# A change to a kernel

A Trainium2 kernel in raw Bass. Each change is traced through the code before it is run; then its result is given, and at the end why.

## The inputs

From the reference program:

~~~python
kernel_name = 'mk_vit_tower_d1_tok_img1024_r4_171a2c'
~~~

The reference program's inputs, by name, type and shape:

~~~text
x: float32 [64, 3, 112, 112]
L0_tok_W: float32 [768, 256]
L0_tok_b: float32 [256]
L0_attn_w_qkv: float32 [256, 768]
L0_attn_w_proj: float32 [256, 256]
L0_attn_b_proj: float32 [256]
L0_ffn_Wr: float32 [8, 256]
L0_ffn_Wqkv: float32 [8, 256, 384]
L0_ffn_Wo: float32 [8, 128, 256]
~~~

## The kernel

This version passes the check below. Parts that the changes do not touch are left out, as marked.

~~~python
from contextlib import ExitStack
import concourse.bass as bass
from concourse import mybir
F32 = mybir.dt.float32
F32R = mybir.dt.float32r
ALU = mybir.AluOpType
ACT = mybir.ActivationFunctionType
AX = mybir.AxisListType.X
P = 128
T = 49
TP = 64
IMGS = 2
PAIRS = 32
D = 256
DC = D // P
KC = 768 // P
PATCH_COLS = IMGS * T
HEADS, HD = 16, 16
HC = HEADS // 2
SC = HC * T
EPS = 1e-5
E, HP, SLOTS = 8, 128, 6
ROT = 32
PS = IMGS * SLOTS
NS = PAIRS * PS
GROUP = 8
GS = GROUP * PS
NG = PAIRS // GROUP
QUAD = 4
NQ = PAIRS // QUAD
NEG = -1.0e30
C_ID = 0
C_COS = C_ID + P
C_SIN = C_COS + HD
C_CAUSAL = C_SIN + HD
C_HEAD = C_CAUSAL + T
C_ROT = C_HEAD + HC
C_MASKF = C_ROT + P
C_SLOT = C_MASKF + GS
C_END = C_SLOT + SLOTS
def view(tile, p0, n, off, dims, dtype=None):
    base = tile[p0:p0 + n, bass.ds(off, 1)] if not isinstance(off, int) else tile[p0:p0 + n, off:off + 1]
    if dtype is not None:
        base = base.bitcast(dtype)
    return bass.AP(tensor=base.tensor, offset=base.offset, ap=[list(base.ap[0])] + [list(d) for d in dims])
def wait(eng, sem, value):
    if isinstance(value, int) and value <= 0:
        return
    eng.wait_ge(sem, value)
def pair_loads(u, j):
    return (u // 2 + 1) * 16 if isinstance(u, int) else (u - j) * 8 + 16
def three_passes(w, x):
    return ((w[0], x[0]), (w[1], x[0]), (w[0], x[1]))
def exists(u, n):
    return not isinstance(u, int) or 0 <= u < n
# ... lines 56 to 63 left out
def build_attention(nc, io, h_all, logits, consts):
    with ExitStack() as ctx:
        def sb(name, cols, dtype=F32):
            return ctx.enter_context(nc.sbuf_tensor(name, [P, cols], dtype))
        def parts(name, cols):
            return sb(name + "_hi", cols, F32R), sb(name + "_lo", cols, F32R)
        def sem(name):
            return ctx.enter_context(nc.semaphore(name))
# ... lines 72 to 75 left out
        xnT_parts = parts("xnT", D)
# ... lines 77 to 84 left out
        xn2T = sb("xn2T", D)
# ... lines 86 to 90 left out
        scores = sb("scores", HEADS * T)
        probs = [sb(f"probs{j}", HEADS * TP) for j in range(2)]
# ... lines 93 to 96 left out
        row_max = sb("row_max", HEADS)
        row_sum = sb("row_sum", HEADS)
        row_inv = sb("row_inv", HEADS)
# ... lines 100 to 109 left out
        def bank(name):
            return ctx.enter_context(nc.psum_tensor(name, [P, 512], F32))
        p_h = bank("p_h")
        p_xT = bank("p_xT")
# ... lines 114 to 116 left out
        p_s = ctx.enter_context(nc.psum_tensor("p_s", [P, 1024], F32))
# ... lines 118 to 121 left out
        s_store = [sem(f"s_store{j}") for j in range(2)]
        pe_h, pe_xT, pe_qk, pe_v, pe_qkT, pe_s, pe_pT, pe_av, pe_proj, pe_x2T, pe_lg = (
            sem(n) for n in ("pe_h", "pe_xT", "pe_qk", "pe_v", "pe_qkT", "pe_s", "pe_pT", "pe_av", "pe_proj",
                             "pe_x2T", "pe_lg"))
        act_whi, act_phi, dve_wlo, dve_xlo, pool_plo, pool_bias = (
            sem(n) for n in ("act_whi", "act_phi", "dve_wlo", "dve_xlo", "pool_plo", "pool_bias"))
        act_xT, act_exp, act_v, act_pT, act_av, act_x2T, act_qkT, act_lg, act_vb = (
            sem(n) for n in ("act_xT", "act_exp", "act_v", "act_pT", "act_av", "act_x2T", "act_qkT", "act_lg",
                             "act_vb"))
        dve_mask, dve_max, dve_shift, dve_rope, dve_rot, dve_xn2, dve_xn, dve_sum, dve_inv = (
            sem(n) for n in ("dve_mask", "dve_max", "dve_shift", "dve_rope", "dve_rot", "dve_xn2", "dve_xn", "dve_sum",
                             "dve_inv"))
        dve_res, dve_st2, dve_mom2, dve_h, dve_st, dve_mom = (
            sem(n) for n in ("dve_res", "dve_st2", "dve_mom2", "dve_h", "dve_st", "dve_mom"))
        pool_kb, pool_norm, pool_rstd, pool_rstd2, dve_eps, dve_eps2 = (
            sem(n) for n in ("pool_kb", "pool_norm", "pool_rstd", "pool_rstd2", "dve_eps", "dve_eps2"))
        N_ZERO = 8
        LOOP = (-2, 6, 30, PAIRS + 3)
        block = ctx.enter_context(nc.Block())
        @block.sync
        def _(sp):
            def load_patches(u, j):
                wait(sp, pool_plo, u - 1)
                sp.dma_start(patches[j][:], io["patchesT"][u]).then_inc(s_pat[j], 16)
            load_patches(0, 0)
            sp.dma_start(w_tok[:].rearrange("p (c n) -> p c n", c=KC),
                         io["L0_tok_W"].rearrange("(c p) n -> p c n", p=P)).then_inc(s_wtok, 16)
            load_patches(1, 1)
            sp.dma_start(b_tok[:], io["L0_tok_b"].partition_broadcast(P)).then_inc(s_w, 16)
            sp.dma_start(consts[:], io["consts"]).then_inc(s_w, 16)
            sp.dma_start(w_qkv[:].rearrange("p (c n) -> p c n", c=DC),
                         io["L0_attn_w_qkv"].rearrange("(c p) n -> p c n", p=P)).then_inc(s_wq, 16)
            sp.dma_start(w_proj[:].rearrange("p (c n) -> p c n", c=DC),
                         io["L0_attn_w_proj"].rearrange("(c p) n -> p c n", p=P)).then_inc(s_wqkv, 16)
            sp.dma_start(b_proj[:], io["L0_attn_b_proj"].partition_broadcast(P)).then_inc(s_wqkv, 16)
            sp.dma_start(w_router[:], io["routerT"]).then_inc(s_wqkv, 16)
            def step(t, j):
                if exists(t - 3, PAIRS):
                    wait(sp, dve_xn2, t - 2)
                    sp.dma_start(io["xn2_dram"][t - 3], xn2[1 - j][:]).then_inc(s_store[1 - j], 16)
                if exists(t + 4, PAIRS):
                    load_patches(t + 4, j)
            run_steps(sp, step, -2, 6, 28, PAIRS + 3)
            for j in range(2):
                sp.wait_ge(s_store[j], 16 * PAIRS // 2)
        @block.tensor
        def _(pe):
            ident = consts[:, C_ID:C_ID + P]
            pe.wait_ge(s_zero, N_ZERO)
            def min_pair(n):
                return min(n, PAIRS) if isinstance(n, int) else n
            def embed(u, j):
# ... lines 174 to 176 left out
                wait(pe, dve_res, u - 4)
                for n, (w, x) in enumerate(three_passes(w_tok_parts, patch_parts[j])):
                    for c in range(KC):
                        last = nc.tensor.matmul(p_h[:, 0:D], x[:, c * P:(c + 1) * P], w[:, c * D:(c + 1) * D],
                                                start=n == 0 and c == 0, stop=n == 2 and c == KC - 1)
                last.then_inc(pe_h, 1)
            def transpose_rows(src, sem_done):
                for c in range(DC):
                    last = nc.tensor.transpose(p_xT[:, c * P:(c + 1) * P], src[:, c * P:(c + 1) * P], ident)
                last.then_inc(sem_done, 1)
            def first_rows(u, j):
                wait(pe, dve_xn, u + 1)
                wait(pe, act_lg, u - 3)
                transpose_rows(xn[j], pe_xT)
            def qkv(u):
                wait(pe, act_xT, u + 1)
                wait(pe, dve_rope, 2 * u)
                for n, (w, x) in enumerate(three_passes(w_qkv_parts, xnT_parts)):
                    if n == 2:
                        wait(pe, dve_xlo, u + 1)
                    for c in range(DC):
                        last = nc.tensor.matmul(p_qk[:], x[:, c * P:(c + 1) * P],
                                                w[:, c * 3 * D:c * 3 * D + 2 * D],
                                                start=n == 0 and c == 0, stop=n == 2 and c == DC - 1)
                last.then_inc(pe_qk, 1)
                wait(pe, act_av, u - 2)
                for n, (w, x) in enumerate(three_passes(w_qkv_parts, xnT_parts)):
                    for c in range(DC):
                        last = nc.tensor.matmul(p_v[:, 0:D], x[:, c * P:(c + 1) * P],
                                                w[:, c * 3 * D + 2 * D:(c + 1) * 3 * D],
                                                start=n == 0 and c == 0, stop=n == 2 and c == DC - 1)
                last.then_inc(pe_v, 1)
            def transpose_probs(u, j):
                wait(pe, pool_norm, u + 1)
                wait(pe, act_pT, 2 * u)
                wait(pe, act_qkT, min_pair(u + 2))
                for half, dst in enumerate((p_pT, p_mix)):
                    for g in range(4):
                        head = 2 * (4 * half + g)
                        last = nc.tensor.transpose(dst[:, g * P:(g + 1) * P],
                                                   probs[j][:, head * TP:(head + 2) * TP], ident)
                    last.then_inc(pe_pT, 1)
            def attend(u):
                wait(pe, act_vb, 4 * (u + 1))
                wait(pe, act_v, min_pair(u + 3))
                for half in range(2):
                    wait(pe, act_pT, 2 * u + half + 1)
                    for b in range(IMGS):
                        for g in range(4):
                            col = D + half * P + b * TP
                            vb = (b * HC + 4 * half + g) * 2 * HD
                            last = nc.tensor.matmul(
                                p_v[32 * g:32 * (g + 1), col:col + TP], v_blocks[:, vb:vb + 2 * HD],
                                probsT[:, (4 * half + g) * P + b * TP:(4 * half + g) * P + (b + 1) * TP],
                                start=True, stop=True)
                last.then_inc(pe_av, 1)
            def second_rows(u, j):
                wait(pe, dve_xn2, u + 1)
                wait(pe, dve_xlo, min_pair(u + 4))
                wait(pe, act_lg, u)
                transpose_rows(xn2[j], pe_x2T)
            def project(u):
                wait(pe, act_av, u + 1)
                wait(pe, dve_h, min_pair(u + 5))
                for c in range(DC):
                    last = nc.tensor.matmul(p_h[:, D:2 * D], attnT[:, c * P:(c + 1) * P],
                                            w_proj[:, c * D:(c + 1) * D], start=c == 0, stop=c == DC - 1)
                last.then_inc(pe_proj, 1)
            def route(u):
                wait(pe, act_x2T, u + 1)
                for c in range(DC):
                    last = nc.tensor.matmul(p_xT[:, D:D + E], xn2T[:, c * P:(c + 1) * P],
                                            w_router[:, c * E:(c + 1) * E], start=c == 0, stop=c == DC - 1)
                last.then_inc(pe_lg, 1)
            def transpose_qk(u):
                wait(pe, dve_rot, u + 1)
                wait(pe, act_pT, 2 * (u - 1))
                for c in range(4):
                    last = nc.tensor.transpose(p_mix[:, c * P:(c + 1) * P], qk_rot[:, c * P:(c + 1) * P], ident)
                last.then_inc(pe_qkT, 1)
            def score(u):
                wait(pe, act_qkT, u + 1)
                wait(pe, dve_mask, u)
                for c in range(DC):
                    wait(pe, pool_kb, 2 * u + c + 1)
                    for b in range(IMGS):
                        last = nc.tensor.matmul(p_s[b * TP:(b + 1) * TP, c * 512:c * 512 + SC],
                                                qkT[:, c * P + b * TP:c * P + (b + 1) * TP],
                                                k_blocks[:, (c * IMGS + b) * SC:(c * IMGS + b + 1) * SC],
                                                start=True, stop=True)
                    last.then_inc(pe_s, 1)
            def step(t, j):
                if exists(t, PAIRS):
                    first_rows(t, j)
                if exists(t - 3, PAIRS):
                    project(t - 3)
                if exists(t, PAIRS):
                    if isinstance(t, int) and t == 0:
                        pe.wait_ge(act_whi, 2)
                        pe.wait_ge(dve_wlo, 2)
                        pe.wait_ge(s_wqkv, 16 * 3)
                    qkv(t)
                if exists(t - 2, PAIRS):
                    transpose_probs(t - 2, j)
                if exists(t - 1, PAIRS):
                    score(t - 1)
                if exists(t - 2, PAIRS):
                    attend(t - 2)
                if exists(t, PAIRS):
                    transpose_qk(t)
                if exists(t - 3, PAIRS):
                    second_rows(t - 3, 1 - j)
                if exists(t + 2, PAIRS):
                    embed(t + 2, j)
                if exists(t - 3, PAIRS):
                    route(t - 3)
# ... lines 293 to 297 left out
        def _(act):
            def patches_high(u, j):
                wait(act, s_pat[j], pair_loads(u, j))
                wait(act, pe_h, u - 1)
                nc.scalar.copy(view(patch_parts[j][0], 0, P, 0, [[P, KC], [TP, IMGS], [1, T]]),
                               view(patches[j], 0, P, 0, [[PATCH_COLS, KC], [T, IMGS], [1, T]])
                               ).then_inc(act_phi, 1)
            def step(t, j):
                if exists(t, PAIRS):
                    wait(act, pe_xT, t + 1)
                    wait(act, pe_v, t)
                    wait(act, dve_xlo, t)
                    nc.scalar.copy(xnT_parts[0][:], p_xT[:, 0:D]).then_inc(act_xT, 1)
                if exists(t + 3, PAIRS) and not (isinstance(t, int) and t < -1):
                    patches_high(t + 3, 1 - j)
                if exists(t, PAIRS):
                    wait(act, pe_v, t + 1)
                    nc.scalar.copy(v_rows[j][:], p_v[:, 0:D]).then_inc(act_v, 1)
                if exists(t - 2, PAIRS):
                    for half, src in enumerate((p_pT, p_mix)):
                        wait(act, pe_pT, 2 * (t - 2) + half + 1)
                        nc.scalar.copy(probsT[:, half * 512:(half + 1) * 512], src[:]).then_inc(act_pT, 1)
                    wait(act, pe_av, t - 1)
                    nc.scalar.copy(attnT[:], p_v[:, D:2 * D]).then_inc(act_av, 1)
                if exists(t, PAIRS):
                    wait(act, pe_qkT, t + 1)
                    wait(act, pool_kb, 2 * t)
                    nc.scalar.copy(qkT[:], p_mix[:]).then_inc(act_qkT, 1)
                if exists(t - 3, PAIRS):
                    wait(act, pe_x2T, t - 2)
                    nc.scalar.copy(xn2T[:], p_xT[:, 0:D]).then_inc(act_x2T, 1)
                if exists(t - 1, PAIRS):
                    wait(act, act_v, t)
                    wait(act, pe_av, t - 1)
                    for half in range(2):
                        for b in range(IMGS):
                            nc.scalar.copy(
                                view(v_blocks, TP * half, TP, b * HC * 2 * HD + half * HD, [[2 * HD, HC], [1, HD]]),
                                view(v_rows[1 - j], TP * b, TP, half * HD, [[2 * HD, HC], [1, HD]]),
                            ).then_inc(act_vb, 1)
                    wait(act, dve_shift, t)
                    wait(act, pe_pT, 2 * (t - 2))
                    nc.scalar.activation(view(probs[1 - j], 0, P, 0, [[TP, HEADS], [1, T]]),
                                         view(scores, 0, P, 0, [[T, HEADS], [1, T]]),
                                         ACT.Exp, scale=float(HD) ** -0.5).then_inc(act_exp, 1)
                if exists(t - 3, PAIRS):
                    wait(act, pe_lg, t - 2)
                    nc.scalar.copy(logits[:, bass.ds((t - 3) * E, E)], p_xT[:, D:D + E]).then_inc(act_lg, 1)
            act.wait_ge(s_zero, N_ZERO)
            patches_high(0, 0)
            act.wait_ge(s_wtok, 16)
            nc.scalar.copy(w_tok_parts[0][:], w_tok[:]).then_inc(act_whi, 1)
            patches_high(1, 1)
            act.wait_ge(s_wq, 16)
            nc.scalar.copy(w_qkv_parts[0][:], w_qkv[:]).then_inc(act_whi, 1)
            run_steps(act, step, -2, 6, 28, PAIRS + 3)
        @block.vector
        def _(dve):
            def softmax_shift(u):
                wait(dve, pe_s, 2 * (u + 1))
                wait(dve, act_exp, u)
                nc.vector.tensor_tensor(view(scores, 0, P, 0, [[SC, DC], [T, HC], [1, T]]),
                                        view(p_s, 0, P, 0, [[512, DC], [T, HC], [1, T]]),
                                        view(consts, 0, P, C_CAUSAL, [[0, DC], [0, HC], [1, T]]),
                                        ALU.add).then_inc(dve_mask, 1)
                wait(dve, dve_mask, u + 1)
                nc.vector.tensor_reduce(row_max[:], view(scores, 0, P, 0, [[T, HEADS], [1, T]]), AX,
                                        ALU.max).then_inc(dve_max, 1)
                wait(dve, dve_max, u + 1)
                s3 = view(scores, 0, P, 0, [[T, HEADS], [1, T]])
                nc.vector.tensor_tensor(s3, s3, view(row_max, 0, P, 0, [[1, HEADS], [0, T]]),
                                        ALU.subtract).then_inc(dve_shift, 1)
            def rope_cos(u):
                wait(dve, pe_qk, u + 1)
                nc.vector.tensor_tensor(view(qk_cos, 0, P, 0, [[HD, 2 * HEADS], [1, HD]]),
                                        view(p_qk, 0, P, 0, [[HD, 2 * HEADS], [1, HD]]),
                                        view(consts, 0, P, C_COS, [[0, 2 * HEADS], [1, HD]]),
                                        ALU.mult).then_inc(dve_rope, 1)
            def rope_sin(u):
                half = HD // 2
                nc.vector.tensor_tensor(view(qk_sin, 0, P, 0, [[HD, 2 * HEADS], [half, 2], [1, half]]),
                                        view(p_qk, 0, P, half, [[HD, 2 * HEADS], [-half, 2], [1, half]]),
                                        view(consts, 0, P, C_SIN, [[0, 2 * HEADS], [half, 2], [1, half]]),
                                        ALU.mult).then_inc(dve_rope, 1)
            def add_eps(u, mom, ve, s_mom, s_eps, s_used):
                wait(dve, s_mom, u + 1)
                wait(dve, s_used, u)
                nc.vector.tensor_scalar(ve[:], mom[:, 1:2], EPS, None, ALU.add).then_inc(s_eps, 1)
            def rope_add(u):
                wait(dve, dve_rope, 2 * (u + 1))
                wait(dve, pe_qkT, u)
                nc.vector.tensor_tensor(qk_rot[:], qk_cos[:], qk_sin[:], ALU.add).then_inc(dve_rot, 1)
            def fence(col):
                nc.vector.memset(fences[:, col:col + 1], 0.0)
            def normalise(u, dst, mom, rs, done):
                nc.vector.tensor_scalar(dst[:], h_all[:, bass.ds(u * D, D)], mom[:, 0:1], rs[:, 0:1],
                                        ALU.subtract, ALU.mult).then_inc(done, 1)
            def step(t, j):
                if exists(t, PAIRS):
                    wait(dve, act_xT, t + 1)
                    wait(dve, pe_v, t)
                    nc.vector.tensor_tensor(xnT_parts[1][:], p_xT[:, 0:D], xnT_parts[0][:].bitcast(F32),
                                            ALU.subtract).then_inc(dve_xlo, 1)
                if exists(t - 3, PAIRS):
                    h_rest = h_all[:, bass.ds((t - 3) * D, D)]
                    wait(dve, pe_proj, t - 2)
                    wait(dve, pool_bias, t - 2)
                    nc.vector.tensor_tensor(h_rest, p_h[:, D:2 * D], h_rest, ALU.add).then_inc(dve_res, 1)
                    wait(dve, dve_res, t - 2)
                    fence(0)
                    nc.vector.bn_stats(stats2[:], h_rest).then_inc(dve_st2, 1)
                if exists(t, PAIRS):
                    rope_cos(t)
                if exists(t - 3, PAIRS):
                    wait(dve, dve_st2, t - 2)
                    fence(1)
                    nc.vector.bn_aggr(moments2[:], stats2[:]).then_inc(dve_mom2, 1)
                if exists(t, PAIRS):
                    rope_sin(t)
                if exists(t - 3, PAIRS):
                    add_eps(t - 3, moments2, var_eps2, dve_mom2, dve_eps2, pool_rstd2)
                if exists(t, PAIRS):
                    rope_add(t)
                if exists(t - 3, PAIRS):
                    wait(dve, pool_rstd2, t - 2)
                    wait(dve, pe_x2T, t - 4)
                    wait(dve, s_store[1 - j], stored(t - 5, j))
                    normalise(t - 3, xn2[1 - j], moments2, rstd2, dve_xn2)
                if exists(t - 1, PAIRS):
                    softmax_shift(t - 1)
                if exists(t + 1, PAIRS):
                    wait(dve, pool_rstd, t + 2)
                    wait(dve, pe_xT, t)
                    normalise(t + 1, xn[1 - j], moments, rstd, dve_xn)
                if exists(t + 2, PAIRS):
                    h_rows = h_all[:, bass.ds((t + 2) * D, D)]
                    wait(dve, pe_h, t + 3)
                    nc.vector.tensor_tensor(h_rows, p_h[:, 0:D], b_tok[:], ALU.add).then_inc(dve_h, 1)
                if exists(t - 1, PAIRS):
                    wait(dve, act_exp, t)
                    nc.vector.tensor_reduce(row_sum[:], view(probs[1 - j], 0, P, 0, [[TP, HEADS], [1, T]]), AX,
                                            ALU.add).then_inc(dve_sum, 1)
                if exists(t - 1, PAIRS):
                    wait(dve, dve_sum, t)
                    wait(dve, pool_norm, t - 1)
                    nc.vector.reciprocal(row_inv[:], row_sum[:]).then_inc(dve_inv, 1)
                if exists(t + 2, PAIRS):
                    wait(dve, dve_h, t + 3)
                    fence(2)
                    nc.vector.bn_stats(stats[:], h_rows).then_inc(dve_st, 1)
                    wait(dve, dve_st, t + 3)
                    fence(3)
                    nc.vector.bn_aggr(moments[:], stats[:]).then_inc(dve_mom, 1)
                    add_eps(t + 2, moments, var_eps, dve_mom, dve_eps, pool_rstd)
            def stored(u, j):
                if isinstance(u, int):
                    return (u // 2 + 1) * 16 if u >= 0 else 0
                return (u - (1 - j)) * 8 + 16
            dve.wait_ge(s_w, 16 * 2)
            dve.wait_ge(act_whi, 1)
            nc.vector.tensor_tensor(w_tok_parts[1][:], w_tok[:], w_tok_parts[0][:].bitcast(F32),
                                    ALU.subtract).then_inc(dve_wlo, 1)
            dve.wait_ge(act_whi, 2)
            nc.vector.tensor_tensor(w_qkv_parts[1][:], w_qkv[:], w_qkv_parts[0][:].bitcast(F32),
                                    ALU.subtract).then_inc(dve_wlo, 1)
            run_steps(dve, step, *LOOP)
        @block.gpsimd
        def _(pool):
            for tile in (v_blocks, probs[0], probs[1]):
                nc.gpsimd.memset(tile[:], 0.0).then_inc(s_zero, 1)
            for tile in patch_parts[0] + patch_parts[1]:
                nc.gpsimd.memset(tile[:].bitcast(F32), 0.0).then_inc(s_zero, 1)
            nc.gpsimd.memset(minus_half[:], -0.5).then_inc(s_zero, 1)
            pool.wait_ge(s_zero, N_ZERO)
            pool.wait_ge(s_w, 16 * 2)
            def patches_low(u, j):
                wait(pool, act_phi, u + 1)
                wait(pool, pe_h, u - 1)
                cols = [[P, KC], [TP, IMGS], [1, T]]
                nc.gpsimd.tensor_tensor(view(patch_parts[j][1], 0, P, 0, cols),
                                        view(patches[j], 0, P, 0, [[PATCH_COLS, KC], [T, IMGS], [1, T]]),
                                        view(patch_parts[j][0], 0, P, 0, cols, F32), ALU.subtract).then_inc(pool_plo, 1)
            def inverse_std(u, ve, rs, s_eps, s_rstd, s_used):
                wait(pool, s_eps, u + 1)
                wait(pool, s_used, u)
                nc.gpsimd.tensor_tensor(rs[:], ve[:], minus_half[:], ALU.pow).then_inc(s_rstd, 1)
            def step(t, j):
                if exists(t, PAIRS):
                    wait(pool, dve_xn, t + 1)
                    h_rows = h_all[:, bass.ds(t * D, D)]
                    nc.gpsimd.tensor_tensor(h_rows, h_rows, b_proj[:], ALU.add).then_inc(pool_bias, 1)
                if exists(t - 3, PAIRS):
                    inverse_std(t - 3, var_eps2, rstd2, dve_eps2, pool_rstd2, dve_xn2)
                if exists(t + 1, PAIRS):
                    inverse_std(t + 1, var_eps, rstd, dve_eps, pool_rstd, dve_xn)
                if exists(t + 3, PAIRS) and not (isinstance(t, int) and t < -1):
                    patches_low(t + 3, 1 - j)
                if exists(t, PAIRS):
                    wait(pool, act_qkT, t + 1)
                    wait(pool, pe_s, 2 * t)
                    for c in range(DC):
                        nc.gpsimd.tensor_tensor(
                            view(k_blocks, 0, P, c * IMGS * SC, [[SC, IMGS], [T, HC], [1, T]]),
                            view(qkT, 0, P, (DC + c) * P, [[TP, IMGS], [0, HC], [1, T]]),
                            view(consts, 0, P, C_HEAD, [[0, IMGS], [1, HC], [0, T]]),
                            ALU.mult).then_inc(pool_kb, 1)
                if exists(t - 1, PAIRS):
                    wait(pool, dve_inv, t)
                    pr = view(probs[1 - j], 0, P, 0, [[TP, HEADS], [1, T]])
                    nc.gpsimd.tensor_tensor(pr, pr, view(row_inv, 0, P, 0, [[1, HEADS], [0, T]]),
                                            ALU.mult).then_inc(pool_norm, 1)
            patches_low(0, 0)
            patches_low(1, 1)
            pool.wait_ge(s_wqkv, 16 * 3)
            run_steps(pool, step, -2, 6, 28, PAIRS + 3)
def build_routing(nc, io, logits, consts, expert_weights, chosen_gate, slot_rows, slot_angles):
    with ExitStack() as ctx:
        def sb(name, cols, rows=P):
            return ctx.enter_context(nc.sbuf_tensor(name, [rows, cols], F32))
        def sem(name):
            return ctx.enter_context(nc.semaphore(name))
        HALVES = 2
        HALF = PAIRS // HALVES
        SETS = HALVES * IMGS
        RING = 4
        PARTS = 4
        QC = QUAD * E * PS
        gates = sb("gates", PAIRS * E)
        chosen = sb("chosen", PAIRS * E * PS)
        gate_rows = sb("gate_rows", SETS * TP)
        code_rows = sb("code_rows", SETS * TP)
        code_cols = sb("code_cols", PAIRS * E)
        top8 = sb("top8", SETS * 8)
# ... lines 531 to 538 left out
        p_rows = ctx.enter_context(nc.psum_tensor("p_rows", [P, 512], F32))
        p_cols = ctx.enter_context(nc.psum_tensor("p_cols", [P, 512], F32))
        banks = [[ctx.enter_context(nc.psum_tensor(f"p_g{j}{c}", [P, 512], F32)) for c in range(DC + 1)]
# ... lines 542 to 549 left out
        def _(sp):
            def load(q, j):
                wait(sp, g_mm, q - RING + 1)
                sp.dma_start(rows[j][:].rearrange("p (q n) -> p q n", q=QUAD),
                             io["xn2_dram"][bass.ds(q * QUAD, QUAD)].rearrange("q p n -> p q n")
                             ).then_inc(g_in[j], 16)
            for q in range(RING):
                load(q, q)
            for e in range(2):
                load_expert_weights(sp, io, expert_weights, e)
            for q in range(RING, NQ):
                load(q, q % RING)
        @block.tensor
        def _(pe):
            ident = consts[:, C_ID:C_ID + P]
            pe.wait_ge(r_gate, 1)
            for h in range(HALVES):
                last = nc.tensor.transpose(p_rows[:, h * P:(h + 1) * P],
                                           gates[:, h * HALF * E:(h + 1) * HALF * E], ident)
            last.then_inc(r_rowsT, 1)
            pe.wait_ge(r_code, 1)
            for h in range(HALVES):
                last = nc.tensor.transpose(p_cols[:, h * P:(h + 1) * P], code_rows[:, h * P:(h + 1) * P], ident)
            last.then_inc(r_codeT, 1)
            def gather(q, k, first):
                pe.wait_ge(g_in[k], 16 if first else 32)
                pe.wait_ge(r_chosen, IMGS * (k // 2 + (1 if first else 1 + PARTS // 2)))
                wait(pe, g_act, q - 1)
                wait(pe, g_dve, (q - 1) * 2)
                for n in range(QUAD):
                    for c in range(DC):
                        nc.tensor.matmul(banks[k % 2][c][:, n * E * PS:(n + 1) * E * PS],
                                         rows[k][:, n * D + c * P:n * D + (c + 1) * P],
                                         chosen[:, bass.ds(q * QC + n * E * PS, E * PS)], start=True, stop=True)
                nc.tensor.matmul(banks[k % 2][DC][:, 0:QC], consts[:, C_ROT:C_ROT + P],
                                 chosen[:, bass.ds(q * QC, QC)], start=True, stop=True).then_inc(g_mm, 1)
            for q in range(RING):
                gather(q, q, True)
            for q in range(RING, NQ):
                gather(q, q % RING, False)
        def spread(copy, dst, base, src, q):
            return copy(view(dst, 0, P, q * (QUAD * PS) + base, [[PS, QUAD], [NS, E], [1, PS]]),
                        view(src, 0, P, 0, [[E * PS, QUAD], [PS, E], [1, PS]]))
        @block.scalar
        def _(act):
            nc.scalar.activation(gates[:], logits[:], ACT.Exp, scale=-1.0).then_inc(r_exp, 1)
            with act.Fori(0, NQ // 2) as i:
                for j in range(2):
                    q = i * 2 + j
                    act.wait_ge(g_mm, q + 1)
                    spread(nc.scalar.copy, slot_rows, 0, banks[j][0], q).then_inc(g_act, 1)
        @block.vector
        def _(dve):
            dve.wait_ge(r_exp, 1)
            nc.vector.tensor_scalar(gates[:], gates[:], 1.0, None, ALU.add).then_inc(r_one, 1)
            dve.wait_ge(r_one, 1)
            nc.vector.reciprocal(gates[:], gates[:]).then_inc(r_gate, 1)
            dve.wait_ge(r_rowsT, 1)
            nc.vector.tensor_copy(gate_rows[:], p_rows[:, 0:SETS * TP]).then_inc(r_rows, 1)
            dve.wait_ge(r_rows, 1)
            dve.wait_ge(r_zero, 2)
# ... lines 611 to 617 left out
            def every(tile, pitch=T):
                return view(tile, 0, P, 0, [[pitch, SETS], [1, T]])
# ... lines 620 to 634 left out
            settle(*[nc.vector.tensor_tensor_scan(a_set(order, k), a_set(taken, k), zeros[:], 0.0,
                                                  ALU.add, ALU.add) for k in range(SETS)])
            nc.vector.tensor_tensor(every(code_rows, TP), every(order), every(taken), ALU.mult).then_inc(r_code, 1)
            dve.wait_ge(r_codeT, 1)
            nc.vector.tensor_copy(code_cols[:], p_cols[:, 0:PAIRS * E]).then_inc(r_cols, 1)
# ... lines 640 to 656 left out
        def _(pool):
            nc.gpsimd.memset(code_rows[:], 0.0).then_inc(r_zero, 1)
            nc.gpsimd.memset(zeros[:], 0.0).then_inc(r_zero, 1)
            nc.gpsimd.memset(chosen[:], 0.0).then_inc(r_clear, 1)
            pool.wait_ge(r_chosen, IMGS * PARTS)
            nc.gpsimd.tensor_tensor(view(chosen_gate, 0, P, 0, [[PS, PAIRS * E], [1, PS]]),
                                    view(chosen, 0, P, 0, [[PS, PAIRS * E], [1, PS]]),
                                    view(gates, 0, P, 0, [[1, PAIRS * E], [0, PS]]), ALU.mult)
class ExpertWeights:
    def __init__(self, nc, ctx):
        def sb(name, cols):
            return ctx.enter_context(nc.sbuf_tensor(name, [P, cols], F32))
        self.qkv = [sb(f"w_e{j}", DC * 3 * HP) for j in range(2)]
        self.out = [sb(f"wo_e{j}", D) for j in range(4)]
        self.qkv_in = [ctx.enter_context(nc.semaphore(f"e_qkv{j}")) for j in range(2)]
        self.out_in = [ctx.enter_context(nc.semaphore(f"e_out{j}")) for j in range(4)]
# ... lines 673 to 676 left out
def build_experts(nc, io, consts, weights, slot_rows, slot_angles, slot_out):
    with ExitStack() as ctx:
        def sb(name, cols, rows=P):
            return ctx.enter_context(nc.sbuf_tensor(name, [rows, cols], F32))
        def sem(name):
            return ctx.enter_context(nc.semaphore(name))
# ... lines 683 to 695 left out
        p_qk = ctx.enter_context(nc.psum_tensor("p_qke", [P, 1024], F32))
        p_v, p_s, p_aT, p_av = (ctx.enter_context(nc.psum_tensor(n, [P, 512], F32))
                                for n in ("p_ve", "p_se", "p_aTe", "p_ave"))
        p_o = ctx.enter_context(nc.psum_tensor("p_oe", [P, 1024], F32))
# ... lines 700 to 710 left out
        def _(sp):
            for e in range(E):
                j = e % 2
                if e == 0:
                    continue
                wait(sp, m_v, e - 1)
                sp.dma_start(x_e[j][:].rearrange("p (c n) -> p c n", c=DC),
                             view(slot_rows, 0, P, e * NS, [[E * NS, DC], [1, NS]])).then_inc(e_in[j], 16)
                if e >= 2:
                    wait(sp, m_o, e - 3)
                    load_expert_weights(sp, io, weights, e)
        @block.tensor
        def _(pe):
# ... lines 724 to 746 left out
            def values(u, j):
# ... lines 748 to 754 left out
                last.then_inc(m_v, 1)
            def scores(u, j):
                wait(pe, g_s, u + 1)
                wait(pe, a_rest, u + 1)
# ... lines 759 to 771 left out
            def project(u):
                wait(pe, a_av, u + 1)
                wait(pe, weights.out_in[u % 4], 16 * (u // 4 + 1))
                wait(pe, a_o, u)
                wait(pe, d_o, u)
                for c in range(DC):
                    last = nc.tensor.matmul(p_o[:, c * 512:c * 512 + NS], wo_e[u % 4][:, c * P:(c + 1) * P],
                                            avT[:], start=True, stop=True)
                last.then_inc(m_o, 1)
            def step(t, j):
                if exists(t, E):
                    queries_keys(t, j)
                if exists(t - 2, E):
                    transpose_attention(t - 2)
                if exists(t - 1, E):
                    scores(t - 1, 1 - j)
                if exists(t - 2, E):
                    attend(t - 2)
                if exists(t, E):
                    values(t, j)
                if exists(t - 2, E):
                    project(t - 2)
            run(pe, step)
        def leave(copy, u, c):
            return copy(view(slot_out, 0, P, (c * E + u) * PS, [[DC * E * PS, PAIRS], [1, PS]]),
                        view(p_o, 0, P, c * 512, [[PS, PAIRS], [1, PS]]))
        @block.scalar
        def _(act):
            def step(t, j):
                if exists(t, E):
                    wait(act, m_qk, t + 1)
                    wait(act, m_s, t - 1)
                    nc.scalar.copy(view(qk[j], 2 * ROT, P - 2 * ROT, 0, [[NS, 2], [1, NS]]),
                                   view(p_qk, 2 * ROT, P - 2 * ROT, 0, [[512, 2], [1, NS]])).then_inc(a_rest, 1)
                if exists(t - 2, E):
                    wait(act, m_aT, t - 1)
                    nc.scalar.copy(aT[:], p_aT[0:GS, 0:NG * GS]).then_inc(a_aT, 1)
                if exists(t - 2, E):
                    wait(act, m_av, t - 1)
                    nc.scalar.copy(avT[:], p_av[:, 0:NS]).then_inc(a_av, 1)
                if exists(t - 1, E):
                    wait(act, d_shift, t)
                    wait(act, m_aT, t - 1)
                    nc.scalar.activation(a_e[:], s_e[:], ACT.Exp, scale=float(HP) ** -0.5).then_inc(a_exp, 1)
                if exists(t, E):
                    wait(act, m_v, t + 1)
                    nc.scalar.copy(v[t % 4][:], p_v[0:GS, :]).then_inc(a_v, 1)
                if exists(t - 2, E):
                    wait(act, m_o, t - 1)
                    leave(nc.scalar.copy, t - 2, 0).then_inc(a_o, 1)
            nc.scalar.copy(x_e[0][:, 0:NS], slot_rows[:, 0:NS]).then_inc(e_first, 1)
            run(act, step)
        @block.vector
        def _(dve):
            def step(t, j):
                if exists(t, E):
                    wait(dve, m_qk, t + 1)
                    wait(dve, g_s, t)
                    for lo, hi in ((0, ROT), (ROT, 0)):
                        nc.vector.tensor_tensor(view(turned, lo, ROT, 0, [[NS, 2], [1, NS]]),
                                                view(p_qk, hi, ROT, 0, [[512, 2], [1, NS]]),
                                                view(slot_angles, 2 * ROT + lo, ROT, t * NS, [[0, 2], [1, NS]]),
                                                ALU.mult).then_inc(d_turn, 1)
                    nc.vector.tensor_tensor(view(straight, 0, 2 * ROT, 0, [[NS, 2], [1, NS]]),
                                            view(p_qk, 0, 2 * ROT, 0, [[512, 2], [1, NS]]),
                                            view(slot_angles, 0, 2 * ROT, t * NS, [[0, 2], [1, NS]]),
                                            ALU.mult).then_inc(d_rope, 2)
                if exists(t - 1, E):
                    u = t - 1
                    wait(dve, m_s, u + 1)
                    wait(dve, a_exp, u)
                    nc.vector.tensor_tensor(view(s_e, 0, GS, 0, [[GS, NG], [1, GS]]),
                                            view(p_s, 0, GS, 0, [[GS, NG], [1, GS]]),
                                            view(consts, 0, GS, C_MASKF, [[0, NG], [1, GS]]),
                                            ALU.add).then_inc(d_mask, 1)
                    wait(dve, d_mask, u + 1)
                    s3 = view(s_e, 0, GS, 0, [[GS, NG], [1, GS]])
                    nc.vector.tensor_reduce(mx[:], s3, AX, ALU.max).then_inc(d_max, 1)
                    wait(dve, d_max, u + 1)
                    nc.vector.tensor_tensor(s3, s3, view(mx, 0, GS, 0, [[1, NG], [0, GS]]),
                                            ALU.subtract).then_inc(d_shift, 1)
                if exists(t - 1, E):
                    u = t - 1
                    wait(dve, a_exp, u + 1)
                    a3 = view(a_e, 0, GS, 0, [[GS, NG], [1, GS]])
                    nc.vector.tensor_reduce(sm[:], a3, AX, ALU.add).then_inc(d_sum, 1)
                    wait(dve, d_sum, u + 1)
                    nc.vector.reciprocal(inv[:], sm[:]).then_inc(d_inv, 1)
                    wait(dve, d_inv, u + 1)
                    nc.vector.tensor_tensor(a3, a3, view(inv, 0, GS, 0, [[1, NG], [0, GS]]),
                                            ALU.mult).then_inc(d_norm, 1)
                if exists(t - 2, E):
                    wait(dve, m_o, t - 1)
                    leave(nc.vector.tensor_copy, t - 2, 1).then_inc(d_o, 1)
            nc.vector.tensor_copy(x_e[0][:, NS:2 * NS], slot_rows[:, E * NS:(E + 1) * NS]).then_inc(e_first, 1)
            run(dve, step)
        @block.gpsimd
        def _(pool):
            for t in range(E):
                wait(pool, d_turn, 2 * (t + 1))
                wait(pool, d_rope, 2 * (t + 1))
                wait(pool, m_s, t - 1)
                nc.gpsimd.tensor_tensor(qk[t % 2][0:2 * ROT, :], straight[:], turned[0:2 * ROT, :],
                                        ALU.add).then_inc(g_s, 1)
def build_scatter(nc, io, consts, h_all, slot_out, chosen_gate):
    with ExitStack() as ctx:
        def sb(name, cols, rows=P):
            return ctx.enter_context(nc.sbuf_tensor(name, [rows, cols], F32))
        def sem(name):
            return ctx.enter_context(nc.semaphore(name))
        ES = E * PS
# ... lines 883 to 886 left out
        p_t = [ctx.enter_context(nc.psum_tensor(f"p_t{j}", [P, 512], F32)) for j in range(2)]
        p_f = [ctx.enter_context(nc.psum_tensor(f"p_f{j}", [P, 512], F32)) for j in range(2)]
# ... lines 889 to 893 left out
        def _(sp):
            def store(q, j):
                wait(sp, c_fin, (q + 1) * QUAD)
                for b in range(IMGS):
                    sp.dma_start(io["out"][bass.ds(q * QUAD, QUAD), b].rearrange("q t n -> t q n"),
                                 final[j][b * TP:b * TP + T, :].rearrange("t (q n) -> t q n", q=QUAD)
                                 ).then_inc(c_out[j], 16)
            with sp.Fori(0, NQ // 2) as i:
                for j in range(2):
                    store(i * 2 + j, j)
            for j in range(2):
                sp.wait_ge(c_out[j], 16 * IMGS * NQ // 2)
# ... lines 906 to 915 left out
        def _(pe):
            ident = consts[:, C_ID:C_ID + P]
            def scatter(u, k):
                wait(pe, c_back, u + 1)
                wait(pe, c_fin, u - 1)
                nc.tensor.matmul(p_f[k % 2][:, 0:D], back[k % 2][:, DC * P:], back[k % 2][:, 0:D],
                                 start=True, stop=True).then_inc(c_mm, 1)
            def body(q, j, k, u):
                if k == 0:
                    wait(pe, c_in, (q + 1) * 2)
                wait(pe, c_back, u - 1)
                for c in range(DC):
                    nc.tensor.transpose(p_t[k % 2][0:ES, c * P:(c + 1) * P],
                                        outs[j][:, (k * DC + c) * ES:(k * DC + c + 1) * ES], ident)
                nc.tensor.transpose(p_t[k % 2][0:ES, DC * P:DC * P + P], gts[j][:, k * ES:(k + 1) * ES],
                                    ident).then_inc(c_T, 1)
                if not (isinstance(u, int) and u == 0):
                    scatter(u - 1, k - 1)
            quads(pe, body)
            scatter(PAIRS - 1, QUAD - 1)
        @block.scalar
        def _(act):
            def body(q, j, k, u):
                wait(act, c_T, u + 1)
                wait(act, c_mm, u - 1)
                nc.scalar.copy(back[k % 2][:], p_t[k % 2][0:ES, 0:DC * P + P]).then_inc(c_back, 1)
            quads(act, body)
        @block.vector
        def _(dve):
            def fetch(q, j):
                wait(dve, c_T, (q - 1) * QUAD)
                nc.vector.tensor_copy(outs[j][:], slot_out[:, bass.ds(q * (QUAD * DC * ES), QUAD * DC * ES)]
                                      ).then_inc(c_in, 1)
                nc.vector.tensor_copy(gts[j][:], chosen_gate[:, bass.ds(q * (QUAD * ES), QUAD * ES)]
                                      ).then_inc(c_in, 1)
            def body(q, j, k, u, ahead=True):
                if k == 1 and ahead:
                    fetch(q + 1, 1 - j)
                wait(dve, c_mm, u + 1)
                if k == 0:
                    wait(dve, c_out[j], (q - j) * 16)
                nc.vector.tensor_tensor(final[j][:, k * D:(k + 1) * D], p_f[k % 2][:, 0:D],
                                        h_all[:, bass.ds(u * D, D)], ALU.add).then_inc(c_fin, 1)
            fetch(0, 0)
            for q in range(2):
                for k in range(QUAD):
                    body(q, q, k, q * QUAD + k)
            with dve.Fori(1, NQ // 2 - 1) as i:
                for j in range(2):
                    for k in range(QUAD):
                        q = i * 2 + j
                        body(q, j, k, q * QUAD + k)
            for q in range(NQ - 2, NQ):
                for k in range(QUAD):
                    body(q, q % 2, k, q * QUAD + k, ahead=q < NQ - 1)
def build(nc, io):
    with ExitStack() as ctx:
        def sb(name, cols):
            return ctx.enter_context(nc.sbuf_tensor(name, [P, cols], F32))
        consts = sb("consts", C_END)
        h_all = sb("h_all", PAIRS * D)
        logits = sb("logits", PAIRS * E)
# ... lines 978 to 986 left out
def constants():
# ... lines 988 to 994 left out
    c[:, C_COS:C_COS + HD] = np.tile(np.cos(ang), 2)
# ... lines 996 to 1006 left out
def kernel(x, L0_tok_W, L0_tok_b, L0_attn_w_qkv, L0_attn_w_proj, L0_attn_b_proj, L0_ffn_Wr, L0_ffn_Wqkv, L0_ffn_Wo):
# ... lines 1008 to 1018 left out
    io = {n: nc.dram_tensor("in_" + n, a.shape, mybir.dt.from_np(a.dtype), kind="ExternalInput").ap()
          for n, a in arrays.items()}
    io["xn2_dram"] = nc.dram_tensor("xn2_dram", (PAIRS, P, D), F32, kind="Internal").ap()
    out = nc.dram_tensor("out_rows", (PAIRS, IMGS, T, D), F32, kind="ExternalOutput").ap()
# ... lines 1023 to 1027 left out
~~~

## The check

Each version is built for the chip and then run in the instruction-level simulator with its race detector on. The run must end, and the outputs must be finite and agree with the reference within bounds. A version can fail by a data race, a semaphore race, a deadlock, NaN or inf, wrong values, a read of memory that it has not written, or a refusal by the build. The simulator fills memory that was never written with NaN and refuses most reads of bytes that still belong to an earlier tile.

## Change 1, to the kernel above

~~~diff
--- before.py
+++ after.py
@@ -186,7 +186,7 @@
                 last.then_inc(sem_done, 1)
             def first_rows(u, j):
                 wait(pe, dve_xn, u + 1)
-                wait(pe, act_lg, u - 3)
+                wait(pe, act_x2T, u - 3)
                 transpose_rows(xn[j], pe_xT)
             def qkv(u):
                 wait(pe, act_xT, u + 1)
@@ -207,10 +207,10 @@
                                                 start=n == 0 and c == 0, stop=n == 2 and c == DC - 1)
                 last.then_inc(pe_v, 1)
             def transpose_probs(u, j):
-                wait(pe, pool_norm, u + 1)
                 wait(pe, act_pT, 2 * u)
                 wait(pe, act_qkT, min_pair(u + 2))
                 for half, dst in enumerate((p_pT, p_mix)):
+                    wait(pe, pool_norm, 2 * u + half + 1)
                     for g in range(4):
                         head = 2 * (4 * half + g)
                         last = nc.tensor.transpose(dst[:, g * P:(g + 1) * P],
@@ -233,7 +233,6 @@
             def second_rows(u, j):
                 wait(pe, dve_xn2, u + 1)
                 wait(pe, dve_xlo, min_pair(u + 4))
-                wait(pe, act_lg, u)
                 transpose_rows(xn2[j], pe_x2T)
             def project(u):
                 wait(pe, act_av, u + 1)
@@ -244,8 +243,9 @@
                 last.then_inc(pe_proj, 1)
             def route(u):
                 wait(pe, act_x2T, u + 1)
+                wait(pe, act_lg, u)
                 for c in range(DC):
-                    last = nc.tensor.matmul(p_xT[:, D:D + E], xn2T[:, c * P:(c + 1) * P],
+                    last = nc.tensor.matmul(p_s[:, SC:SC + E], xn2T[:, c * P:(c + 1) * P],
                                             w_router[:, c * E:(c + 1) * E], start=c == 0, stop=c == DC - 1)
                 last.then_inc(pe_lg, 1)
             def transpose_qk(u):
@@ -256,8 +256,8 @@
                 last.then_inc(pe_qkT, 1)
             def score(u):
                 wait(pe, act_qkT, u + 1)
-                wait(pe, dve_mask, u)
                 for c in range(DC):
+                    wait(pe, dve_mask, 2 * u - 1 + c)
                     wait(pe, pool_kb, 2 * u + c + 1)
                     for b in range(IMGS):
                         last = nc.tensor.matmul(p_s[b * TP:(b + 1) * TP, c * 512:c * 512 + SC],
@@ -335,14 +335,15 @@
                                 view(v_blocks, TP * half, TP, b * HC * 2 * HD + half * HD, [[2 * HD, HC], [1, HD]]),
                                 view(v_rows[1 - j], TP * b, TP, half * HD, [[2 * HD, HC], [1, HD]]),
                             ).then_inc(act_vb, 1)
-                    wait(act, dve_shift, t)
-                    wait(act, pe_pT, 2 * (t - 2))
-                    nc.scalar.activation(view(probs[1 - j], 0, P, 0, [[TP, HEADS], [1, T]]),
-                                         view(scores, 0, P, 0, [[T, HEADS], [1, T]]),
-                                         ACT.Exp, scale=float(HD) ** -0.5).then_inc(act_exp, 1)
+                    for c in range(DC):
+                        wait(act, dve_shift, 2 * (t - 1) + c + 1)
+                        wait(act, pe_pT, 2 * (t - 3) + c + 1)
+                        nc.scalar.activation(view(probs[1 - j], 0, P, c * HC * TP, [[TP, HC], [1, T]]),
+                                             view(scores, 0, P, c * SC, [[T, HC], [1, T]]),
+                                             ACT.Exp, scale=float(HD) ** -0.5).then_inc(act_exp, 1)
                 if exists(t - 3, PAIRS):
                     wait(act, pe_lg, t - 2)
-                    nc.scalar.copy(logits[:, bass.ds((t - 3) * E, E)], p_xT[:, D:D + E]).then_inc(act_lg, 1)
+                    nc.scalar.copy(logits[:, bass.ds((t - 3) * E, E)], p_s[:, SC:SC + E]).then_inc(act_lg, 1)
             act.wait_ge(s_zero, N_ZERO)
             patches_high(0, 0)
             act.wait_ge(s_wtok, 16)
@@ -354,19 +355,21 @@
         @block.vector
         def _(dve):
             def softmax_shift(u):
-                wait(dve, pe_s, 2 * (u + 1))
-                wait(dve, act_exp, u)
-                nc.vector.tensor_tensor(view(scores, 0, P, 0, [[SC, DC], [T, HC], [1, T]]),
-                                        view(p_s, 0, P, 0, [[512, DC], [T, HC], [1, T]]),
-                                        view(consts, 0, P, C_CAUSAL, [[0, DC], [0, HC], [1, T]]),
-                                        ALU.add).then_inc(dve_mask, 1)
-                wait(dve, dve_mask, u + 1)
+                for c in range(DC):
+                    wait(dve, pe_s, 2 * u + c + 1)
+                    wait(dve, act_exp, 2 * u - 1 + c)
+                    nc.vector.tensor_tensor(view(scores, 0, P, c * SC, [[T, HC], [1, T]]),
+                                            view(p_s, 0, P, c * 512, [[T, HC], [1, T]]),
+                                            view(consts, 0, P, C_CAUSAL, [[0, HC], [1, T]]),
+                                            ALU.add).then_inc(dve_mask, 1)
+                wait(dve, dve_mask, 2 * (u + 1))
                 nc.vector.tensor_reduce(row_max[:], view(scores, 0, P, 0, [[T, HEADS], [1, T]]), AX,
                                         ALU.max).then_inc(dve_max, 1)
                 wait(dve, dve_max, u + 1)
-                s3 = view(scores, 0, P, 0, [[T, HEADS], [1, T]])
-                nc.vector.tensor_tensor(s3, s3, view(row_max, 0, P, 0, [[1, HEADS], [0, T]]),
-                                        ALU.subtract).then_inc(dve_shift, 1)
+                for c in range(DC):
+                    s3 = view(scores, 0, P, c * SC, [[T, HC], [1, T]])
+                    nc.vector.tensor_tensor(s3, s3, view(row_max, 0, P, c * HC, [[1, HC], [0, T]]),
+                                            ALU.subtract).then_inc(dve_shift, 1)
             def rope_cos(u):
                 wait(dve, pe_qk, u + 1)
                 nc.vector.tensor_tensor(view(qk_cos, 0, P, 0, [[HD, 2 * HEADS], [1, HD]]),
@@ -393,11 +396,6 @@
                 nc.vector.tensor_scalar(dst[:], h_all[:, bass.ds(u * D, D)], mom[:, 0:1], rs[:, 0:1],
                                         ALU.subtract, ALU.mult).then_inc(done, 1)
             def step(t, j):
-                if exists(t, PAIRS):
-                    wait(dve, act_xT, t + 1)
-                    wait(dve, pe_v, t)
-                    nc.vector.tensor_tensor(xnT_parts[1][:], p_xT[:, 0:D], xnT_parts[0][:].bitcast(F32),
-                                            ALU.subtract).then_inc(dve_xlo, 1)
                 if exists(t - 3, PAIRS):
                     h_rest = h_all[:, bass.ds((t - 3) * D, D)]
                     wait(dve, pe_proj, t - 2)
@@ -434,13 +432,20 @@
                     wait(dve, pe_h, t + 3)
                     nc.vector.tensor_tensor(h_rows, p_h[:, 0:D], b_tok[:], ALU.add).then_inc(dve_h, 1)
                 if exists(t - 1, PAIRS):
-                    wait(dve, act_exp, t)
-                    nc.vector.tensor_reduce(row_sum[:], view(probs[1 - j], 0, P, 0, [[TP, HEADS], [1, T]]), AX,
-                                            ALU.add).then_inc(dve_sum, 1)
+                    for c in range(DC):
+                        wait(dve, act_exp, 2 * (t - 1) + c + 1)
+                        nc.vector.tensor_reduce(row_sum[:, c * HC:(c + 1) * HC],
+                                                view(probs[1 - j], 0, P, c * HC * TP, [[TP, HC], [1, T]]), AX,
+                                                ALU.add).then_inc(dve_sum, 1)
                 if exists(t - 1, PAIRS):
-                    wait(dve, dve_sum, t)
-                    wait(dve, pool_norm, t - 1)
+                    wait(dve, dve_sum, 2 * t)
+                    wait(dve, pool_norm, 2 * (t - 1))
                     nc.vector.reciprocal(row_inv[:], row_sum[:]).then_inc(dve_inv, 1)
+                if exists(t + 1, PAIRS):
+                    wait(dve, act_xT, t + 2)
+                    wait(dve, pe_v, t + 1)
+                    nc.vector.tensor_tensor(xnT_parts[1][:], p_xT[:, 0:D], xnT_parts[0][:].bitcast(F32),
+                                            ALU.subtract).then_inc(dve_xlo, 1)
                 if exists(t + 2, PAIRS):
                     wait(dve, dve_h, t + 3)
                     fence(2)
@@ -503,9 +508,10 @@
                             ALU.mult).then_inc(pool_kb, 1)
                 if exists(t - 1, PAIRS):
                     wait(pool, dve_inv, t)
-                    pr = view(probs[1 - j], 0, P, 0, [[TP, HEADS], [1, T]])
-                    nc.gpsimd.tensor_tensor(pr, pr, view(row_inv, 0, P, 0, [[1, HEADS], [0, T]]),
-                                            ALU.mult).then_inc(pool_norm, 1)
+                    for c in range(DC):
+                        pr = view(probs[1 - j], 0, P, c * HC * TP, [[TP, HC], [1, T]])
+                        nc.gpsimd.tensor_tensor(pr, pr, view(row_inv, 0, P, c * HC, [[1, HC], [0, T]]),
+                                                ALU.mult).then_inc(pool_norm, 1)
             patches_low(0, 0)
             patches_low(1, 1)
             pool.wait_ge(s_wqkv, 16 * 3)
~~~

### Trace

1. The diff, hunk by hunk.
- `first_rows`: the wait on `act_lg` u-3 becomes `act_x2T` u-3 (bank `p_xT`).
- `transpose_probs`: one `pool_norm` wait becomes one per half, 2u+half+1.
- `second_rows`: loses its `act_lg` wait.
- `route`: gains `act_lg` u. Its output moves from `p_xT[:, D:D+E]` to `p_s[:, SC:SC+E]`.
- `score`: the `dve_mask` wait becomes per c, 2u-1+c.
- ACT: exp is split in two, with `dve_shift` and `pe_pT` waits per half. The logits copy reads `p_s`.
- DVE `softmax_shift`: mask and subtract are split by c; the max stays whole.
- DVE step: the `xnT_parts[1]` subtraction moves from the head of step t (pair t) to late in step t (pair t+1). `row_sum` is split, and the reciprocal waits are rescaled.
- Pool: the normalisation is split, two `pool_norm` increments per pair.

2. Do the rescaled counters fit? For pair u, mask c brings `dve_mask` to 2u+c+1. `score(u)` c must follow mask(u-1, c), whose count is 2(u-1)+c+1 = 2u-1+c, as written. For u=0 the values are -1 and 0 and are skipped; u=1 gives 1 and 2; u=31 gives 61 and 62. Mask (u, c) rewrites `scores` half c after exp(u-1, c), count 2u-1+c, which matches. Exp for pair t-1 waits `dve_shift` 2(t-1)+c+1, which is its own half.

3. Could exp overwrite probabilities still being transposed? `probs[1 - j]` for pair t-1 was last used by pair t-3. Half c of that pair is transposed from heads 8c to 8c+7 and brings `pe_pT` to 2(t-3)+c+1, exactly the new wait. Exp half c writes columns 512c to 512c+511, the same heads. Pool's and DVE's earlier accesses precede those transposes through `pool_norm` and `dve_inv`.

4. Sum, reciprocal and normalisation: `row_sum` halves reach `dve_sum` 2t for pair t-1, and the reciprocal waits 2t. `row_inv` is rewritten after `pool_norm` 2(t-1), both halves of pair t-2. `transpose_probs` half h waits 2u+h+1. Each Pool instruction works on the same partitions and distinct columns. The views stay inside: row_max columns 8..15 for c=1, and scores columns 392..783.

5. Does the moved low-part subtraction deadlock? In DVE step t it needs `act_xT` t+2, hence `first_rows(t+1)` in PE step t+1. That needs `dve_xn` t+2, issued earlier in DVE step t, and `act_x2T` t-2, from ACT step t. PE step t needs `dve_xn2` t-2 and `dve_rot` t+1, both earlier in DVE step t, and `dve_xlo` t+1, now from DVE step t-1. ACT step t needs `dve_shift` 2t, also earlier in DVE step t. Pool step t needs `dve_eps` t+2 from DVE step t-1, and `dve_inv` t, which precedes the moved block. The first trip is t=-1, pair 0; the last is t=30, pair 31. No cycle appears in the printed lines.

6. Does that move leave a hazard on `xnT_parts` or `p_xT`? `wait(dve, pe_v, t + 1)` keeps the low part of pair t until both products have used it. `qkv(t+1)` waits `dve_xlo` t+2 before its third pass. ACT rewrites the high part only after `dve_xlo` t. `second_rows(t-3)` waits `dve_xlo` t+1, and `first_rows` follows the second-row copy through `act_x2T`. Without logits in `p_xT`, the removed `act_lg` waits guard nothing there. The early-step ordering of `p_h` also survives, as `project`'s wait on `dve_h` and `embed`'s on `dve_res` are unchanged.

7. Where do the logits land? SC = 392, so columns 392 to 399, bytes 1568 to 1599 of the first 2 KiB bank of `p_s`. Score c=0 occupies columns 0 to 391 of that same bank, over all quadrants. The output is fp32 on TensorE and in bounds. Both route matmuls are adjacent, so no score start falls inside their accumulation. The first clears bits, not score data.

8. Can the ACT logits read meet a bank neighbour? In ACT step t it follows exp(t-1), which waited for both subtractions and therefore both masks. The next bank-0 write, `score(t)`, follows `qkv(t+1)`, whose `act_xT` t+2 comes after this copy in ACT's strict FIFO. That read is ordered.

9. Can `route(t-3)` write bank 0 while DVE reads it for mask (t-1, c=0)? At t=6, PE issues `score(5)`, `attend(4)`, `transpose_qk(6)`, `second_rows(3)`, `embed(8)`, `route(3)`. Mask (5, 0) becomes eligible once `pe_s` reaches 11. On DVE it comes after `normalise(3)`, which increments `dve_xn2` to 4.
- `second_rows(3)` waits `dve_xn2` 4, which is before the mask.
- `transpose_qk(6)` waits `dve_rot` 7, also before it.
- `embed(8)` prints `dve_res` 4, also before it; lines 174 to 176 are left out.
- `route(3)` waits `act_x2T` 4. ACT makes that copy before exp(5), so it brings no `dve_shift` of pair 5. Its `act_lg` 3 comes from ACT step 5, which covers pair 4's masks only.
No printed wait puts mask (5, 0) before `route(3)`. The next `dve_mask` wait covering it is in `score(6)`, in PE step 7.

10. Does the disjointness of columns close this? The Trainium skill's PSUM page says that a TensorE write and a VectorE read in one bank and quadrant collide even at disjoint columns, and are to be guarded by bank and quadrant. Both accesses cover all four quadrants. The embed's eighteen matmuls probably give the mask time to finish, but duration is not an ordering. The pattern recurs from t=3 (route(0), mask of pair 2) to t=32 (route(29), mask of pair 31).

11. Forecast: the handshakes balance and no value error follows. The fault is the unordered pair of step 9, `route` writing `p_s[:, SC:SC + E]` against the mask's read of `p_s` bank 0, expected as a PSUM bank race. Remaining doubt is whether the check judges by bytes or by actual time, and what the left-out embed lines hold.

Verdict before the run: it fails with a data race (chance of passing: 35 in 100).

### Result

The version failed with a data race.

~~~text
PsumBankConflict: PSUM bank conflict (core 0): PE WRITE(p_s) and the earlier DVE READ(p_s) both use PSUM bank 5, partitions 0-31, and nothing orders them: the earlier instruction is DVE instruction #76 and engine PE is only synchronized with DVE instructions through #75.
Prior Instruction I-1825 : DVE TensorTensor wait:S[act_exp]>=3 out=[dt.float32@scores_set:[[784, 128], [1, 392]]] in=[dt.float32@p_s_set:[[1024, 128], [1, 392]], dt.float32@consts_set+160:[[447, 128], [0, 8], [1, 49]]] op=AluOpType.add  update:S[dve_mask]++1
Current Instruction I-470 :  PE Matmult wait:S[act_x2T]>=1 out=[dt.float32@p_s_set+392:[[1024, 128], [1, 8]]] in=[dt.float32@w_router_set:[[16, 128], [1, 8]], dt.float32@xn2T_set:[[256, 128], [1, 128]]] start_tensor_calc=True stop_tensor_calc=False tile_size=(128, 128) tile_position=(0, 0) 
~~~

## Trying a fix

Step 9's fault: `act_x2T` 1 is `route(0)`, `act_exp` 3 mask (2, 0), bank 5 the first of `p_s`. `route` must await that mask. Step 8 slips likewise: without `qkv(32)`, `score(31)` does not await the copy of logits 28; it needs `act_lg` 29.

~~~diff
--- before.py
+++ after.py
@@ -245,4 +245,5 @@
                 wait(pe, act_x2T, u + 1)
                 wait(pe, act_lg, u)
+                wait(pe, dve_mask, 2 * min_pair(u + 3) - 1)
                 for c in range(DC):
                     last = nc.tensor.matmul(p_s[:, SC:SC + E], xn2T[:, c * P:(c + 1) * P],
@@ -256,4 +257,5 @@
                 last.then_inc(pe_qkT, 1)
             def score(u):
+                wait(pe, act_lg, u - 2)
                 wait(pe, act_qkT, u + 1)
                 for c in range(DC):
~~~

Mask (u+2, 0) brings `dve_mask` to 2u+5, capped at 63 for the last routes. It needs score c=0 and rotations, issued earlier in the same PE step, so no cycle appears. `act_lg` u-2 comes from the previous step's route, and closes the tail where no `act_xT` wait remains. The remaining risk is another hidden race or a left-out line; the printed handshakes otherwise balance. Chance of passing: 85 in 100.

The patched version passed the check.

The pass confirms both waits together; neither was run alone, so that `score` needs its wait rests on the printed lines, and the patched version was not run on a chip. The patch cures: `route` gives up overlap with mask c=0, and the `score` wait adds order only for `score(31)`. No other printed place needs mending. The try's "rotations, issued earlier in the same PE step" is wrong: rotations run on DVE; PE issues their `qkv`.

## Why change 1 failed

The Trainium skill's PSUM page decides it: a TensorE write and a VectorE read in one bank and quadrant collide even at disjoint columns. A chip is exposed whenever they overlap in time, with error 1004 and mostly wrong reads; whether embed's matmuls always separate them was not measured. Before the change `route` wrote logits to `p_xT`, so it never touched the mask's bank.

The trace in hindsight. The forecast named the race that the run reported, and step 9 decided it. The result settles step 11's doubt about bytes, since disjoint columns were refused.

Step 8 is false at the tail: "The next bank-0 write, `score(t)`, follows `qkv(t+1)`" and "That read is ordered". At t=31, `score(31)` waits `act_qkT` 32 and `dve_mask` 61, and `transpose_probs(30)` needs exp(30); all precede the ACT copy of logits 28. That PE write and ACT read are unordered in the failing version, which was not run that far. The patched version orders them. Step 11, which names one unordered pair as the fault, leaves this second pair out. Step 3 overstates a write: exp half c writes only 49 of each 64 columns in its range, and the step's conclusion stands.

Step 10's timing remark about embed was a guess; steps 9 and 11 noted its left-out lines.

To carry over. When a result moves into spare columns of a PSUM bank, order both its write and its read against every other engine's access to that bank in the same quadrants. Check the last trips separately, where a step that carried the ordering no longer exists.
